# A change to a kernel

A Trainium2 kernel in raw Bass for eight cores. Each change is traced through the code before it is run; then its result is given, and at the end why.

## The inputs

From the reference program:

~~~python
kernel_name = 'mk_flamingo_gated_d1_seqx_r8_214b67'
~~~

The reference program's inputs, by name, type and shape, before any split over the cores:

~~~text
x: float32 [32, 64, 256]
ctx_2048: float32 [32, 64, 256]
g_xattn: float32 [1]
g_ffn: float32 [1]
L0_xattn_Wq: float32 [512, 64]
L0_xattn_Wkv: float32 [1024, 64]
L0_xattn_Wout: float32 [64, 512]
L0_xattn_bout: float32 [64]
L0_ffn_gate_w: float32 [8, 256]
L0_ffn_w1: float32 [8, 128, 256]
L0_ffn_w2: float32 [8, 256, 128]
L0_ffn_w3: float32 [8, 128, 256]
L0_ffn_ws1: float32 [128, 256]
L0_ffn_ws2: float32 [256, 128]
L0_ffn_ws3: float32 [128, 256]
~~~

## The kernel

This version passes the check below. Parts that the changes do not touch are left out, as marked.

~~~python
from contextlib import ExitStack
import numpy as np
import concourse.bass as bass
from concourse import mybir
F32 = mybir.dt.float32
F32R = mybir.dt.float32r
ALU = mybir.AluOpType
ACT = mybir.ActivationFunctionType
AX = mybir.AxisListType
CORES = 8
P = 128
B_ALL, C, N = 32, 64, 256
B = B_ALL // CORES
HEADS, DH = 8, 64
E_ROUTED, INTER = 8, 128
EXPERTS = E_ROUTED + 1
D = N
PAIRS = B // 2
TOK = B * C
JB = N // P
DB = D // P
EPS = 1e-5
LAG = 2
SECONDS_AFTER = {4: [0], 5: [1], 6: [2, 3], 7: [4], 8: [5, 6], 9: [7], 10: [8]}
SPLIT_AFTER = {4: [2], 5: [3, 4], 6: [5], 7: [6]}
ADDED_AFTER = {3: [0], 4: [1], 5: [2], 6: [3], 7: [4], 8: [5, 6]}
LATE = EXPERTS - 2
EARLY = 4
BUSY = {"start": 18, "products": 3, "keys": 2, "tokens": 1}
G_BUFS = LAG + 1
SPLIT_IN = {1: [0], 2: [1], 3: [2], 4: [3], 5: [4, 5], 6: [6], 7: []}
LOW_IN = {1: [], 2: [0, 1], 3: [], 4: [2, 3], 5: [4, 5], 6: [], 7: [6]}
AT_ONCE = 1
W_COLS = 2 * DB * INTER + D
UC = C + 1
K_ID, K_EARLIER = 0, P
K_GATE = K_EARLIER + E_ROUTED ** 2
K_BO = K_GATE + 2
K_ROUTE = K_BO + 1
K_COLS = K_ROUTE + DB * E_ROUTED
HALF = HEADS // 2
HALVES, DUOS = 2 * B, 4 * B
LAST = B - 1
TURNS = range(1, HALVES)
STEP = C // 2
MAX_ROWS = C + STEP + 1
COLS = 64
GROUPS = [(0, 1, 2), (3, 4, 5), (6, 7)]
LAST_GROUPS = [(0, 1), (2, 3), (4,), (5,), (6,), (7,)]
NG = len(GROUPS)
LAST_BANKS = NG * LAST + len(LAST_GROUPS) - 2
RING_PAIRS = 3
def uses_in(n):
    scores, maxima, keys = -n % RING_PAIRS, (1 - n) % RING_PAIRS, (2 - n) % RING_PAIRS
    other = [("V", (n + 1) // 2, keys)] if n % 2 else [("Y", 0, keys)] if n == HALVES - 2 else []
    if n == 1:
        uses = [("S", 2 * n + 3, maxima), ("G", n + 2, keys), ("P", 2 * n + 1, scores), ("S", 2 * n + 4, maxima), *other, ("M", n + 1, scores)]
    elif n == HALVES - 1:
        uses = [("P", 2 * n, scores), ("X", 0, maxima), ("P", 2 * n + 1, scores)]
    else:
        uses = [("P", 2 * n, scores), ("G", n + 2, keys), ("S", 2 * n + 3, maxima), ("M", n + 1, maxima if n == HALVES - 2 else scores if other else keys)]
        uses += [*other, ("S", 2 * n + 4, maxima), ("P", 2 * n + 1, scores)]
    many = {"P": DUOS, "S": 2 * HALVES, "G": HALVES, "V": B, "M": HALVES, "Y": 1, "X": 1}
    return [((use, i), pair) for use, i, pair in uses if i < many[use] and (use, i) not in HEAD]
HEAD = {("G", 0): 0, ("S", 0): 1, ("S", 1): 2, ("G", 1): 0, ("P", 0): 1, ("M", 0): 2, ("S", 2): 0, ("P", 1): 1, ("S", 3): 2,
        ("G", 2): 0, ("M", 1): 1, ("S", 4): 1, ("P", 2): 2}
PAIRS_USED = [*HEAD.items()] + [use for n in TURNS for use in uses_in(n)]
RING, PAIR_OF = [[used[k] for used in PAIRS_USED] for k in range(2)]
RING_AT = {use: n for n, use in enumerate(RING)}
EARLIER = [max((m for m in range(n) if PAIR_OF[m] == PAIR_OF[n]), default=None) for n in range(len(RING))]
def groups_of(b):
    return GROUPS if b < LAST else LAST_GROUPS
def group_of(b, h):
    grp = [h in heads for heads in groups_of(b)].index(True)
    return groups_of(b)[grp], NG * b + grp
def normed(m):
    return m + 1 if m < NG * LAST else NG * LAST + LAST_GROUPS[m - NG * LAST][-1] + 1
def shape_constants():
    k = np.zeros((P, K_GATE), np.float32)
    k[:, K_ID:K_ID + P] = np.eye(P)
    k[:, K_EARLIER:K_GATE] = np.tri(E_ROUTED, k=-1).reshape(-1)
    return k
def need(eng, sem, value):
    if value > 0:
        eng.wait_ge(sem, value)
def build(nc, wqk, wvo, small, xc, xres, w_all, out):
    with ExitStack() as stack:
        def sb(name, shape, dt=F32):
            return stack.enter_context(nc.sbuf_tensor(name, shape, dt))
        def sem(name):
            return stack.enter_context(nc.semaphore(name))
# ... lines 92 to 101 left out
        nl = sb("nl", [P, HEADS, C], F32R)
        tg = sb("tg", [P, 2])
        tgb = sb("tgb", [P, 1])
        warm = sb("warm", [P, 1])
# ... lines 106 to 118 left out
        xl = [sb(f"xl{b}", [P, N], F32R) for b in range(B)]
        ch = [None] + [sb(f"ch{b}", [P, N], F32R) for b in range(1, B)]
        cl = [None] + [sb(f"cl{b}", [P, N], F32R) for b in range(1, B)]
        kh = [sb(f"kh{q}", [P, 2, N], F32R) for q in range(3)]
        kl = [sb(f"kl{q}", [P, 2, N], F32R) for q in range(3)]
# ... lines 124 to 157 left out
        ring_banks = stack.enter_context(nc.psum_tensor("ring_banks", [P, RING_PAIRS, 2, 512], F32))
        pa_banks = stack.enter_context(nc.psum_tensor("pa_banks", [P, 2, 512], F32))
        pa = [pa_banks[:, t, :] for t in range(2)]
        phu = [ring_banks[:, 2, 0, :], ring_banks[:, 2, 1, :], ring_banks[:, 0, 1, :], ring_banks[:, 1, 1, :]]
        def gate_of(e):
            return phu[e % len(phu)][:, 0:TOK]
        def up_of(e):
            return phu[(e + (e == EXPERTS - 1)) % len(phu)][:, TOK:2 * TOK]
        def hidden_of(e):
            return {LATE: phu[3][:, 0:TOK], EXPERTS - 1: phu[0][:, TOK:2 * TOK]}[e] if e >= LATE else g[e % G_BUFS][:, :]
        def by_tokens(e):
            return phu[e].rearrange("p (t m i) -> p t m i", t=PAIRS, i=INTER)
        def by_pairs(t):
            return t.rearrange("p (t i) -> p t i", t=PAIRS)
        def gate_and_up(e):
            return [by_tokens(e)[:, :, m, :] for m in range(2)] if e < EARLY else [by_pairs(gate_of(e)), by_pairs(up_of(e))]
        py = [pa, [ring_banks[:, q, 0, :] for q in range(2)]]
        def result_of(e, t):
            return (phu[2 + t] if e == LATE else py[t][min(e, LATE) % 2])[:, 0:D]
        mprod = ring_banks[:, 2, :, 0:HEADS // 4 * C].rearrange("p i (k c) -> p i k c", c=C)
        nprod = pa_banks[:, :, 0:HEADS // 2 * C].rearrange("p o (k c) -> p o k c", c=C)
        wvo_in, small_in, x0_in, c0_in, xc1_in, xc_in, xr_in = (sem(f"{n}_in") for n in ("wvo", "small", "x0", "c0", "xc1", "xc", "xr"))
        wqk_in = [sem(f"wqk_in{i}") for i in range(2)]
# ... lines 181 to 184 left out
        mz_done = sem("mz_done")
        tanh_done = sem("tanh_done")
        tg_done = sem("tg_done")
        mprod_done = sem("mprod_done")
# ... lines 189 to 192 left out
        nf_done = sem("nf_done")
        first_values = sem("first_values")
        nh_done = sem("nh_done")
        nl_done = sem("nl_done")
# ... lines 197 to 206 left out
        ring_filled = sem("ring_filled")
        kh_done = sem("kh_done")
        kl_done = sem("kl_done")
        u_done = sem("u_done")
        max_done = sem("max_done")
        mi_done = sem("mi_done")
        first_maxima = sem("first_maxima")
        first_in = sem("first_in")
        exp_done = sem("exp_done")
        av_filled = sem("av_filled")
        rz_done = sem("rz_done")
# ... lines 218 to 259 left out
        def rows_of(g):
            return slice(C * g, C * g + C)
        def ring_of(use, i):
            return ring_banks[:, PAIR_OF[RING_AT[use, i]], :, :]
        def filled(eng, use, i):
            eng.wait_ge(ring_filled, RING_AT[use, i] + 1)
        def turned_rows(t):
            return ring_banks[:, 0, 1, 0:D].rearrange("p (d i) -> p d i", i=P) if t < PAIRS - 1 else pa_banks[:, 0:DB, 0:P]
        def by_duos(t):
            return t[:, :, :].rearrange("r (i p g) c -> r p i (g c)", p=2, g=2)
        def by_halves(t):
            return t.rearrange("r p (i g) c -> r p i (g c)", g=2)
        def w1_of(w, m, db):
            return w[:, (m * DB + db) * INTER:(m * DB + db + 1) * INTER]
        def w13_of(w, db):
            return w[:, 0:2 * DB * INTER].rearrange("p (m d i) -> p d m i", m=2, i=INTER)[:, db, :, :]
        def split_of(e):
            return (glo_early, e + 1) if e < EARLY else (glo_done, e - EARLY + 1) if e < LATE else (glo_late, e - LATE + 1)
        def w2_of(w):
            return w[:, 2 * DB * INTER:]
        def sums_bank(m):
            return ring_banks[:, m - LAST_BANKS, 0, :] if m >= LAST_BANKS else pa[m % 2]
        def group_units(t, heads):
            return t[:, 0:len(heads) * JB * UC].rearrange("p (k c) -> p k c", c=UC)
        def sums_of(t):
            return pa[1][:, N:2 * N] if t == PAIRS - 1 else ring_of("Y", t)[:, 0, 0:N]
        def logits_of(t):
            return ring_banks[:, 1, 0, E_ROUTED * t:E_ROUTED * (t + 1)]
        first_rows = ring_banks[0:MAX_ROWS, 0, :, N:N + JB * C]
        ZEROS = 3 + 2
        SEL = 1 + 4
# ... lines 291 to 312 left out
        def _(pe):
            def keep_busy(times, banks):
                for _ in range(times):
                    pe.matmul(banks[0:1, 0, 0:N], zeros[:, :], zeros[:, :].broadcast_to([P, N]), start=True, stop=True)
            def key_projections(i):
                pe.wait_ge(wqk_in[i], 16)
                for k in range(2 * i, 2 * i + 2):
                    for odd in range(2):
                        rows = rows_of(odd)
                        mm = pe.matmul(mprod[rows, i, k - 2 * i, :], wqk_s[rows, k, 0:C], wqk_s[rows, k, C:2 * C], start=True, stop=True)
                mm.then_inc(mprod_done, 1)
            def value_projections():
                pe.wait_ge(wvo_in, 16)
                for k in range(HEADS // 2):
                    for to in range(2):
                        for odd in range(2):
                            rows = rows_of(odd)
                            mm = pe.matmul(nprod[rows_of(to), odd, k, :], wvo_s[rows, k, 0:C], wvo_s[rows, k, C:2 * C], start=True, stop=True)
                mm.then_inc(nprod_done, 1)
            order = iter(RING)
            def ring(use, i):
                if (use, i) not in RING_AT:
                    return
                assert next(order) == (use, i)
                turn = RING_AT[use, i]
                if EARLIER[turn] is not None:
                    last, j = RING[EARLIER[turn]]
                    pe.wait_ge(*{"P": (exp_done, j + 1), "S": (max_done, j + 1), "G": (kl_done, j + 1), "V": (u_done, j + 1),
                                 "M": (mi_done, j + 1), "Y": (res_done, j + 1), "X": (xt_done, j + 1)}[last])
                product = {"P": duo_scores, "S": hi_scores, "G": keys, "V": values, "M": max_rows, "Y": turn_sums, "X": turn_tokens}[use]
                product(ring_of(use, i), i).then_inc(ring_filled, 1)
            def keys(banks, m):
                b, i = divmod(m, 2)
                if m == 0:
                    keep_busy(BUSY["products"], banks)
                if b == 0:
                    pe.wait_ge(mf_done, i + 1)
                    pe.wait_ge(c0_in, 16)
                    for p in range(2):
                        rows = rows_of(p)
                        heads = mf[rows, 2 * i:2 * i + 2, :].rearrange("r k c -> r (k c)")
                        mm = pe.matmul(banks[:, p, 0:N], heads, xc_s[rows, 0, 1, :], start=True, stop=True)
                    return mm
                pe.wait_ge(ml_done, 1)
                pe.wait_ge(ch_done, b)
                for step, (w, moving) in enumerate(((mh, ch), (ml, ch), (mh, cl))):
                    if step == 2:
                        pe.wait_ge(cl_done, b)
                    for p in range(2):
                        rows = rows_of(p)
                        heads = w[rows, 2 * i:2 * i + 2, :].rearrange("r k c -> r (k c)")
                        mm = pe.matmul(banks[:, p, 0:N], heads, moving[b][rows, :], start=(step == 0), stop=(step == 2))
                return mm
            def values(banks, b):
                pe.wait_ge(nh_done, 1)
                pe.wait_ge(cl_done, b)
                for step, (rows_t, w) in enumerate(((ch, nh), (cl, nh), (ch, nl))):
                    if step == 2:
                        pe.wait_ge(nl_done, 1)
                    for jb in range(JB):
                        rows = rows_of(jb)
                        mm = pe.matmul(banks[:, jb, :], rows_t[b][rows, P * jb:P * jb + P], w[rows, :, :].rearrange("r h c -> r (h c)"),
                                       start=(step == 0), stop=(step == 2))
                return mm
            def values_at_once():
                pe.wait_ge(nf_done, 1)
                for jb in range(JB):
                    rows = rows_of(jb)
                    mm = pe.matmul(pa[jb], xc_s[rows, 0, 1, P * jb:P * jb + P], nf[rows, :, :].rearrange("r h c -> r (h c)"), start=True, stop=True)
                mm.then_inc(first_values, 1)
            def hi_scores(banks, s):
                m, p = divmod(s, 2)
                b = m // 2
                if s == 0:
                    keep_busy(BUSY["keys"], banks)
                pe.wait_ge(kh_done, m + 1)
                pe.wait_ge(xh_done, b + 1)
                if s == 1:
                    pe.wait_ge(mf_done, 2)
                for ib in range(JB):
                    for g in range(2):
                        rows = rows_of(g)
                        mm = pe.matmul(banks[:, g, N * ib:N * ib + N], xh[b][rows, P * ib:P * ib + P], kh[m % 3][rows, p, :],
                                       start=(ib == 0), stop=(ib == JB - 1))
                return mm
            def turned_maxima(out, of):
                for ib in range(JB):
                    for s in range(2):
                        rows = rows_of(s)
                        mm = pe.matmul(out[:, s, C * ib:C * ib + C], of[rows, ib, 0:MAX_ROWS], ident_r[rows, C * s:C * s + C], start=True, stop=True)
                return mm
            def max_rows(banks, m):
                pe.wait_ge(max_done, 2 * (m + 1))
                return turned_maxima(banks[0:MAX_ROWS, :, 0:JB * C], nmax[m % 2])
            def first_max_rows():
                pe.wait_ge(max_done, 1)
                pe.wait_ge(kh_done, 2)
                pe.wait_ge(consts_done, 1)
                pe.wait_ge(zero_done, ZEROS)
                turned_maxima(first_rows, nmax_first).then_inc(first_maxima, 1)
            def duo_products(banks, d):
                m, p = divmod(d, 2)
                b = m // 2
                pe.wait_ge(kl_done, m + 1)
                pe.wait_ge(xl_done, b + 1)
                for step, (w, moving) in enumerate(((kh, xh), (kl, xh), (kh, xl))):
                    for jb in range(JB):
                        for g in range(2):
                            rows = rows_of(g)
                            pe.matmul(banks[:, g, N * jb:N * jb + N], w[m % 3][rows, p, P * jb:P * jb + P], moving[b][rows, :],
                                      start=(step == 0 and jb == 0), stop=False)
            def duo_scores(banks, d):
                m, p = divmod(d, 2)
                if d not in (0, 2):
                    duo_products(banks, d)
                if d == 0:
                    pe.wait_ge(sel_done, SEL)
                    pe.wait_ge(first_in, 1)
                else:
                    pe.wait_ge(mi_done, m + 1)
                rows_in = mx_first if d == 0 else mx[m % 2]
                for g in range(2):
                    rows = rows_of(g)
                    mm = pe.matmul(banks[:, g, :].rearrange("j (b i) -> j b i", i=N), sel[rows, p, :],
                                   rows_in[rows, :].unsqueeze(1).broadcast_to([C, JB, N]), start=False, stop=True)
                return mm
            def weighted(d):
                if not 0 <= d < DUOS:
                    return
                b, k = divmod(d, 4)
                pe.wait_ge(exp_done, d + 1)
                if k == 0:
                    pe.wait_ge(u_done, b + 1)
                for g in range(2):
                    h = 2 * k + g
                    heads, m = group_of(b, h)
                    if h == heads[0] and 2 <= m < LAST_BANKS:
                        pe.wait_ge(norm_done, normed(m - 2))
                    units = group_units(sums_bank(m), heads)
                    for ib in range(JB):
                        for jb in range(JB):
                            for q in range(0, P, COLS):
                                mm = pe.matmul(units[q:q + COLS, JB * heads.index(h) + ib, :], ex[d % 4][:, g, jb, P * ib + q:P * ib + q + COLS], u[b % 2][:, jb, h, :],
                                               start=(jb == 0), stop=(jb == JB - 1))
                    mm.then_inc(av_filled, 1)
            def turn_sums(banks, t):
                for p in range(2):
                    pe.wait_ge(acc_done[p], t + 1)
                for ib in range(JB):
                    mm = pe.transpose(sums_of(t)[:, P * ib:P * ib + P], acc[t][:, ib, :, :].rearrange("p b c -> p (b c)"), kst[:, K_ID:K_ID + P])
                return mm
            def residual_tokens(t):
                pe.wait_ge(xr_done, 1)
                pe.wait_ge(norm_done, normed(LAST_BANKS - 2))
                pe.matmul(sums_of(t), kst[:, K_ID:K_ID + P], xr[:, t, :], start=True, stop=False)
            def add_sums(t):
                pe.wait_ge(acc_done[0], t + 1)
                pe.wait_ge(norm_done, NG * LAST + HEADS)
                for ib in range(JB):
                    mm = pe.matmul(sums_of(t)[:, P * ib:P * ib + P], acc[t][:, ib, :, :].rearrange("p b c -> p (b c)"), kst[:, K_ID:K_ID + P],
                                   start=False, stop=(ib == JB - 1))
                return mm
            def turn_tokens(banks, t):
                for db in range(DB):
                    pe.wait_ge(tn_done, DB * t + db + 1)
                    mm = pe.transpose(turned_rows(t)[:, db, :], tn[:, t, P * db:P * db + P], kst[:, K_ID:K_ID + P])
                    if db < DB - 1:
                        mm.then_inc(turn_filled, 1)
                return mm
            def route(t):
                pe.wait_ge(xt_done, t + 1)
                for db in range(DB):
                    gate_t = kst[:, K_ROUTE + E_ROUTED * db:K_ROUTE + E_ROUTED * (db + 1)]
                    mm = pe.matmul(logits_of(t), xt[:, db, P * t:P * t + P], gate_t, start=(db == 0), stop=(db == DB - 1))
                return mm
            def hidden_by_tokens(e, t):
                cols, products = slice(P * t, P * t + P), by_tokens(e)[:, t, :, :]
                pe.wait_ge(wl_done, e + 1)
                if e == 2 and t < PAIRS - 1:
                    pe.wait_ge(xt_done, 1)
                for db in range(DB):
# ... lines 494 to 500 left out
            def turn_hidden(e):
                pe.wait_ge(g_done, e + 1)
                for t in range(PAIRS):
                    mm = pe.transpose(phu[e][:, P * t:P * t + P], g[e % G_BUFS][:, P * t:P * t + P], kst[:, K_ID:K_ID + P])
                mm.then_inc(hidden_turned, 1)
            def first(e):
                pe.wait_ge(wl_done, e + 1)
                if e - len(phu) in range(EARLY):
                    pe.wait_ge(glo_early, e - len(phu) + 1)
                else:
                    need(pe, g_done, e - len(phu) + 1 + (e == EXPERTS - 1))
                for m, bank_ in enumerate((gate_of(e), up_of(e))):
# ... lines 513 to 515 left out
                    for db in range(DB):
                        mm = pe.matmul(bank_, w1_of(w_hi[e], m, db), xtl[:, db, :], start=False, stop=(db == DB - 1))
                    if e == EXPERTS - 1 and m == 0:
                        mm.then_inc(gate_filled, 1)
                mm.then_inc(hu_filled, 1)
            pe.wait_ge(nothing_done, 1)
            keep_busy(BUSY["start"], ring_of("G", 0))
            key_projections(0)
            ring("G", 0)
            key_projections(1)
            ring("S", 0)
            ring("S", 1)
            ring("G", 1)
            value_projections()
            first_max_rows()
            pe.wait_ge(max_done, 1)
            duo_products(ring_of("P", 0), 0)
            ring("P", 0)
            values_at_once()
            ring("M", 0)
            ring("S", 2)
            ring("P", 1)
            ring("S", 3)
            ring("G", 2)
            weighted(0)
            ring("M", 1)
            pe.wait_ge(max_done, 4)
            duo_products(ring_of("P", 2), 2)
            ring("S", 4)
            ring("P", 2)
            for n in TURNS:
                if n > 1:
                    ring("P", 2 * n)
                if n == 1:
                    ring("S", 2 * n + 3)
                    weighted(1)
                    ring("G", n + 2)
                    ring("P", 2 * n + 1)
                    ring("S", 2 * n + 4)
                    ring("V", 1)
                    weighted(2)
                    ring("M", n + 1)
                    continue
                ring("G", n + 2)
                ring("S", 2 * n + 3)
                weighted(2 * n - 1)
                if n < HALVES - 1:
                    weighted(2 * n)
                ring("M", n + 1)
                if n % 2:
                    ring("V", (n + 1) // 2)
                if n == HALVES - 2:
                    ring("Y", 0)
                if n == HALVES - 1:
                    ring("X", 0)
                ring("S", 2 * n + 4)
                ring("P", 2 * n + 1)
            weighted(DUOS - 2)
            weighted(DUOS - 1)
            residual_tokens(PAIRS - 1)
            hidden_by_tokens(0, 0)
            add_sums(PAIRS - 1).then_inc(ring_filled, 1)
            for e in range(1, EARLY - 1):
                hidden_by_tokens(e, 0)
            route(0)
            keep_busy(BUSY["tokens"], pa_banks)
            turn_tokens(None, PAIRS - 1).then_inc(ring_filled, 1)
            hidden_by_tokens(EARLY - 1, 0)
            def second(e):
                pe.wait_ge(*split_of(e))
                if e == 0:
                    pe.wait_ge(lg_done, 1)
                for t in range(PAIRS):
                    if e != LATE:
                        need(pe, (y2_done[0], ys_done)[t], min(e, LATE) - 1)
                    rows, y = slice(P * t, P * t + P), result_of(e, t)
                    pe.matmul(y, gh[e % G_BUFS][:, rows], w2_of(w_hi[e]), start=True, stop=False)
                    pe.matmul(y, gh[e % G_BUFS][:, rows], w2_of(w_lo[e]), start=False, stop=False)
                    mm = pe.matmul(y, gl[e % G_BUFS][:, rows], w2_of(w_hi[e]), start=False, stop=True)
                    mm.then_inc(y2_filled[t], 1)
            for e in range(EARLY):
# ... lines 597 to 604 left out
                for done in SECONDS_AFTER[e]:
                    second(done)
                if e - LAG < EARLY:
                    turn_hidden(e - LAG)
        @block.scalar
        def _(act):
            def context_high(b):
                act.wait_ge(*((xc1_in, 16) if b == 1 else (xc_in, 16)))
                act.activation(ch[b][:, :], xc_s[:, b, 1, :], ACT.Copy).then_inc(ch_done, 1)
            def key_weights(i):
                act.wait_ge(mprod_done, i + 1)
                act.activation(mf[:, 2 * i:2 * i + 2, :], mprod[:, i, :, :], ACT.Copy).then_inc(mf_done, 1)
            def value_weights():
                act.wait_ge(nprod_done, 1)
                act.activation(by_duos(nf), by_halves(nprod), ACT.Copy).then_inc(nf_done, 1)
            def keys_high(m):
                if not 0 <= m < HALVES:
                    return
                filled(act, "G", m)
                act.activation(kh[m % 3][:, :, :], ring_of("G", m)[:, :, 0:N], ACT.Copy).then_inc(kh_done, 1)
            def max_in(m):
                if not 0 <= m < HALVES:
                    return
                filled(act, "M", m)
                if m < 2:
                    act.wait_ge(mz_done, m + 2)
                act.activation(mx[m % 2][0:MAX_ROWS, :].rearrange("r (b s i) -> r b s i", s=2, i=C),
                               ring_of("M", m)[0:MAX_ROWS, :, 0:JB * C].rearrange("r s (b i) -> r b s i", i=C), ACT.Copy).then_inc(mi_done, 1)
            def first_max_in():
                act.wait_ge(first_maxima, 1)
                act.wait_ge(mz_done, 1)
                act.activation(mx_first[0:MAX_ROWS, :].rearrange("r (b s i) -> r b s i", s=2, i=C),
                               first_rows.rearrange("r s (b i) -> r b s i", i=C), ACT.Copy).then_inc(first_in, 1)
            def expo(d):
                if not 0 <= d < DUOS:
                    return
                filled(act, "P", d)
                need(act, av_filled, 2 * (d - 4) + 2)
                act.activation(ex[d % 4][:, :, :, :].rearrange("j g b i -> j g (b i)"), ring_of("P", d), ACT.Exp).then_inc(exp_done, 1)
            def values_out(b):
                if b >= B:
                    return
                if b == 0:
                    act.wait_ge(first_values, 1)
                else:
                    filled(act, "V", b)
                need(act, av_filled, HEADS * (b - 1))
                act.wait_ge(tanh_done, 1)
                act.activation(u[b % 2][:, :, :, 0:C], (pa_banks[:, :, :] if b == 0 else ring_of("V", b)).rearrange("p b (h c) -> p b h c", c=C), ACT.Copy, scale=tg[:, 0:1]).then_inc(u_done, 1)
            def weights_high(e):
                act.wait_ge(w_in[e], 16)
                act.activation(w_hi[e][:, :], w_raw[e][:, :], ACT.Copy).then_inc(wh_done, 1)
            def turned_high(t):
                if t < PAIRS - 1:
                    filled(act, "X", t)
                    act.activation(xth[:, :, P * t:P * t + P], turned_rows(t), ACT.Copy).then_inc(xth_done, DB)
                    return
                for db in range(DB):
                    act.wait_ge(*((turn_filled, (DB - 1) * t + db + 1) if db < DB - 1 else (ring_filled, len(RING) + 2)))
                    act.activation(xth[:, db, P * t:P * t + P], turned_rows(t)[:, db, :], ACT.Copy).then_inc(xth_done, 1)
            def turned(t):
                act.wait_ge(xtl_done, DB * (t + 1))
                act.activation(xt[:, :, P * t:P * t + P], turned_rows(t), ACT.Copy).then_inc(xt_done, 1)
            act.dma_start(xc_s[:, 0, 0, :], xc[:, 0, 0, :]).then_inc(x0_in, 16)
            act.dma_start(xc_s[:, 0, 1, :], xc[:, 0, 1, :]).then_inc(c0_in, 16)
            key_weights(0)
            keys_high(0)
            key_weights(1)
            act.wait_ge(mf_done, 2)
            act.activation(mh[:, :, :], mf[:, :, :], ACT.Copy).then_inc(mh_done, 1)
            keys_high(1)
            value_weights()
            first_max_in()
            act.wait_ge(small_in, 16)
            act.activation(tg[:, :], kst[:, K_GATE:K_GATE + 2], ACT.Tanh).then_inc(tanh_done, 1)
            expo(0)
            max_in(0)
            context_high(1)
            values_out(0)
            expo(1)
            keys_high(2)
            max_in(1)
            act.wait_ge(nf_done, 1)
            act.activation(nh[:, :, :], nf[:, :, :], ACT.Copy).then_inc(nh_done, 1)
            for n in TURNS:
                expo(2 * n)
                keys_high(n + 2)
                if n % 2 and (n + 3) // 2 < B:
                    context_high((n + 3) // 2)
                if n == 1:
                    expo(2 * n + 1)
                    values_out(1)
                    max_in(n + 1)
                    weights_high(0)
                    continue
                for e in SPLIT_IN[n]:
                    weights_high(e)
                max_in(n + 1)
                if n % 2:
                    values_out((n + 1) // 2)
                if n == HALVES - 1:
                    turned_high(0)
                expo(2 * n + 1)
            turned(0)
            for e in range(HALVES - 1, EXPERTS):
                weights_high(e)
            act.activation(warm[:, :], tg[:, 0:1], ACT.Silu).then_inc(table_done, 1)
            act.wait_ge(bnt_done, PAIRS)
            act.activation(x1[:, PAIRS - 1, :], sums_of(PAIRS - 1), ACT.Copy).then_inc(res_done, 1)
            turned_high(PAIRS - 1)
            turned(PAIRS - 1)
            def silu(e):
                act.wait_ge(*((hu_filled, e + 1) if e < EXPERTS - 1 else (gate_filled, 1)))
                need(act, g_done, e - 1)
                act.activation(by_pairs(hs[e % 2][:, :]), gate_and_up(e)[0], ACT.Silu).then_inc(silu_done, 1)
            def hidden_high(e):
                act.wait_ge(*((hidden_turned, e + 1) if e < EARLY else (g_done, e + 1)))
                need(act, y2_filled[1], e - G_BUFS + 1)
                act.activation(gh[e % G_BUFS][:, :], phu[e][:, 0:TOK] if e < EARLY else hidden_of(e), ACT.Copy).then_inc(ghi_done, 1)
            def result_out(e):
                act.wait_ge(y2_filled[1], e + 1)
                act.wait_ge(comb_done, 1)
                need(act, y2_done[1], e - 1)
                act.activation(ys[e % 2][:, :], result_of(e, 1), ACT.Copy, scale=comb[:, 1, e:e + 1]).then_inc(ys_done, 1)
            for e in range(EARLY):
                silu(e)
# ... lines 731 to 745 left out
        def _(dve):
# ... lines 747 to 750 left out
            def stats(b):
                dve.wait_ge(*((x0_in, 16) if b == 0 else (xc1_in, 16) if b == 1 else (xc_in, 16)))
                dve.bn_stats(bn6[:, b, :], xc_s[:, b, 0, :]).then_inc(bn_done, 1)
            def aggregate(b):
                dve.wait_ge(bn_done, b + 1)
                dve.bn_aggr(mv[:, b, :], bn6[:, b, :]).then_inc(stats_done, 1)
            def norm_high(b):
                dve.wait_ge(rstd_done, min(b + 1, 3))
                dve.tensor_scalar(xh[b][:, :], xc_s[:, b, 0, :], mv[:, b, 0:1], rstd[:, b:b + 1], ALU.subtract, ALU.mult).then_inc(xh_done, 1)
            def norm_full(b):
                dve.tensor_scalar(xn[b][:, :], xc_s[:, b, 0, :], mv[:, b, 0:1], rstd[:, b:b + 1], ALU.subtract, ALU.mult).then_inc(xn_done, 1)
            def keys_low(m):
                if not 0 <= m < HALVES:
                    return
                if m == 1:
                    dve.wait_ge(first_in, 1)
                dve.wait_ge(kh_done, m + 1)
                dve.tensor_tensor(kl[m % 3][:, :, :], ring_of("G", m)[:, :, 0:N], kh[m % 3][:, :, :].bitcast(F32), ALU.subtract).then_inc(kl_done, 1)
            def maxima(s):
                if not 0 <= s < 2 * HALVES:
                    return
                m, p = divmod(s, 2)
                filled(dve, "S", s)
                to = nmax_first if s == 0 else nmax[m % 2]
                columns = to[:, :, :].rearrange("i b (g p c) -> i g b p c", p=2, c=STEP)[:, :, :, p, 0]
                dve.tensor_reduce(columns, ring_of("S", s).rearrange("i g (b j) -> i g b j", j=N), AX.X, ALU.max, negate=True).then_inc(max_done, 1)
            def denominators(b, grp):
                heads, m = groups_of(b)[grp], NG * b + grp
                dve.wait_ge(av_filled, HEADS * b + heads[-1] + 1)
                at = JB * heads[0]
                dve.reciprocal(rz[:, b, at:at + JB * len(heads)], group_units(sums_bank(m), heads)[:, :, C]).then_inc(rz_done, 1)
            def divide(b, grp):
                heads, m = GROUPS[grp], NG * b + grp
                dve.wait_ge(rz_done, m + 1)
                need(dve, acc_done[b % 2], b // 2)
                units, at = JB * len(heads), JB * heads[0]
                dve.tensor_tensor(o[b % 2].rearrange("p h b c -> p (h b) c")[:, at:at + units, :], group_units(sums_bank(m), heads)[:, :, 0:C],
                                  rz[:, b, at:at + units].unsqueeze(2).broadcast_to([P, units, C]), ALU.mult).then_inc(norm_done, 1)
            def divide_and_add(grp):
                heads, m = groups_of(LAST)[grp], NG * LAST + grp
                dve.wait_ge(rz_done, m + 1)
                for h in heads:
                    need(dve, norm_done, NG * LAST + h if h > 0 else 0)
                    for ib in range(JB):
                        unit, at = JB * heads.index(h) + ib, JB * h + ib
                        total, part, rest = acc[LAST // 2][:, ib, LAST % 2, :], group_units(sums_bank(m), heads)[:, unit, 0:C], rz[:, LAST, at:at + 1]
                        if h == 0:
                            ins = dve.tensor_scalar(total, part, rest, None, ALU.mult)
                        else:
                            ins = dve.scalar_tensor_tensor(out=total, in0=part, scalar=rest, in1=total, op0=ALU.mult, op1=ALU.add)
                    ins.then_inc(norm_done, 1)
            def normalized(d):
                if not 0 <= d < DUOS:
                    return
                b, k = divmod(d, 4)
                if b < LAST:
                    if k > 0:
                        denominators(b, k - 1)
                        divide(b, k - 1)
                else:
                    for grp, heads in enumerate(LAST_GROUPS):
                        if heads[-1] // 2 == k:
                            denominators(b, grp)
                            divide_and_add(grp)
            def residual(t):
                filled(dve, "Y", t)
                dve.wait_ge(xr_done, 1)
                dve.tensor_tensor(x1[:, t, :], sums_of(t), xr[:, t, :], ALU.add).then_inc(res_done, 1)
            def token_stats(t):
                if t < PAIRS - 1:
                    dve.wait_ge(res_done, t + 1)
                else:
                    dve.wait_ge(ring_filled, len(RING) + 1)
                dve.bn_stats(bn6t[:, t, :], x1[:, t, :] if t < PAIRS - 1 else sums_of(t)).then_inc(bnt_done, 1)
                dve.wait_ge(bnt_done, t + 1)
                dve.bn_aggr(mvt[:, t, :], bn6t[:, t, :]).then_inc(statt_done, 1)
            def token_norm(t):
                dve.wait_ge(res_done, t + 1)
                dve.wait_ge(rstdt_done, t + 1)
                for db in range(DB):
                    cols = slice(P * db, P * db + P)
                    dve.tensor_scalar(tn[:, t, cols], x1[:, t, cols], mvt[:, t, 0:1], rstdt[:, t:t + 1], ALU.subtract, ALU.mult).then_inc(tn_done, 1)
            def turned_low(t):
                cols = slice(P * t, P * t + P)
                if t < PAIRS - 1:
                    dve.wait_ge(xth_done, DB * (t + 1))
                    dve.tensor_tensor(xtl[:, :, cols], turned_rows(t), xth[:, :, cols].bitcast(F32), ALU.subtract).then_inc(xtl_done, DB)
                    return
                for db in range(DB):
                    dve.wait_ge(xth_done, DB * t + db + 1)
                    dve.tensor_tensor(xtl[:, db, cols], turned_rows(t)[:, db, :], xth[:, db, cols].bitcast(F32), ALU.subtract).then_inc(xtl_done, 1)
            def logits_out():
                dve.wait_ge(ring_filled, len(RING) + 3)
                dve.tensor_copy(logit[:, :, :].rearrange("p t e -> p (t e)"), ring_banks[:, 1, 0, 0:PAIRS * E_ROUTED]).then_inc(lg_done, 1)
# ... lines 845 to 848 left out
            keys_low(0)
            maxima(0)
            maxima(1)
            keys_low(1)
            stats(1)
            aggregate(1)
            maxima(2)
            maxima(3)
            norm_high(1)
            keys_low(2)
            maxima(4)
            for n in TURNS:
# ... lines 861 to 888 left out
                if n == 4:
                    dve.wait_ge(tanh_done, 1)
                    dve.tensor_tensor(tgb[:, :], tg[:, 0:1], kst[:, K_BO:K_BO + 1], ALU.mult).then_inc(tg_done, 1)
                    dve.tensor_copy(comb[:, :, 0], tg[:, 1:2].broadcast_to([P, PAIRS])).then_inc(tg_done, 1)
            normalized(DUOS - 2)
            normalized(DUOS - 1)
# ... lines 895 to 897 left out
            def hidden_up(e):
                dve.wait_ge(silu_done, e + 1)
                if e == EXPERTS - 1:
                    dve.wait_ge(hu_filled, e + 1)
                if e >= G_BUFS:
                    dve.wait_ge(*split_of(e - G_BUFS))
                dve.tensor_tensor(by_pairs(hidden_of(e)), by_pairs(hs[e % 2][:, :]), gate_and_up(e)[1], ALU.mult).then_inc(g_done, 1)
            def hidden_low_early(e):
                dve.wait_ge(ghi_done, e + 1)
                dve.tensor_tensor(gl[e % G_BUFS][:, :], phu[e][:, 0:TOK], gh[e % G_BUFS][:, :].bitcast(F32), ALU.subtract).then_inc(glo_early, 1)
            def add_expert(e, t):
                dve.wait_ge(y2_filled[t], e + 1)
                need(dve, y2_done[t], e)
                dve.scalar_tensor_tensor(out=x1[:, t, :], in0=result_of(e, t), scalar=comb[:, t, e:e + 1], in1=x1[:, t, :],
                                         op0=ALU.mult, op1=ALU.add).then_inc(y2_done[t], 1)
            def over_experts(t):
                return t[:, :].unsqueeze(2).broadcast_to([P, PAIRS, E_ROUTED])
            def hidden_low_late(e):
                dve.wait_ge(ghi_done, e + 1)
                dve.tensor_tensor(gl[e % G_BUFS][:, :], hidden_of(e), gh[e % G_BUFS][:, :].bitcast(F32), ALU.subtract).then_inc(glo_late, 1)
# ... lines 918 to 968 left out
        def _(pool):
# ... lines 970 to 981 left out
            def rstd_of(bs, at):
                pool.wait_ge(stats_done, bs.stop)
                pool.tensor_tensor(ve[:, bs], mv[:, bs, 1], eps[:, bs], ALU.add).then_inc(ve_done, 1)
                pool.wait_ge(ve_done, at + 2)
                pool.tensor_tensor(rstd[:, bs], ve[:, bs], minus_half[:, bs], ALU.pow).then_inc(rstd_done, 1)
            def context_low(b):
                pool.wait_ge(ch_done, b)
                pool.tensor_tensor(cl[b][:, :], xc_s[:, b, 1, :], ch[b][:, :].bitcast(F32), ALU.subtract).then_inc(cl_done, 1)
            def x_low(b):
                pool.wait_ge(xn_done, b + 1)
                pool.wait_ge(xh_done, b + 1)
                pool.tensor_tensor(xl[b][:, :], xn[b][:, :], xh[b][:, :].bitcast(F32), ALU.subtract).then_inc(xl_done, 1)
            def weights_low(e):
                pool.wait_ge(wh_done, e + 1)
                pool.tensor_tensor(w_lo[e][:, :], w_raw[e][:, :], w_hi[e][:, :].bitcast(F32), ALU.subtract).then_inc(wl_done, 1)
            def add_first_heads(b):
                pool.wait_ge(norm_done, NG * b + 2)
                s = o[b % 2].rearrange("p h b c -> p h (b c)")
                pool.tensor_tensor(s[:, 0:3, :], s[:, 0:3, :], s[:, 3:6, :], ALU.add).then_inc(add_done, 1)
                pool.wait_ge(add_done, 2 * b + 1)
                pool.tensor_tensor(s[:, 0, :], s[:, 0, :], s[:, 2, :], ALU.add).then_inc(add_done, 1)
            def add_last_heads(b):
                pool.wait_ge(norm_done, NG * (b + 1))
                pool.wait_ge(add_done, 2 * (b + 1))
                pool.tensor_tensor(o[b % 2][:, 0:2, :, :], o[b % 2][:, 0:2, :, :], o[b % 2][:, HEADS - 2:HEADS, :, :], ALU.add).then_inc(two_done, 1)
                pool.wait_ge(two_done, b + 1)
                pool.tensor_tensor(acc[b // 2][:, :, b % 2, :], o[b % 2][:, 0, :, :], o[b % 2][:, 1, :, :], ALU.add).then_inc(acc_done[b % 2], 1)
            def residual_x():
                pool.wait_ge(xr_in, 16)
                pool.wait_ge(tg_done, 1)
                pool.tensor_tensor(xr[:, :, :].rearrange("p t d -> p (t d)"), xr[:, :, :].rearrange("p t d -> p (t d)"),
                                   tgb[:, :].broadcast_to([P, PAIRS * D]), ALU.add).then_inc(xr_done, 1)
            def token_rstd(t):
                pool.wait_ge(statt_done, t + 1)
                pool.tensor_tensor(vet[:, t:t + 1], mvt[:, t, 1:2], eps[:, 0:1], ALU.add).then_inc(vet_done, 1)
                pool.wait_ge(vet_done, t + 1)
                pool.tensor_tensor(rstdt[:, t:t + 1], vet[:, t:t + 1], minus_half[:, 0:1], ALU.pow).then_inc(rstdt_done, 1)
            rstd_of(slice(0, 1), 1)
            x_low(0)
            pool.wait_ge(small_in, 16)
            pool.tensor_scalar(ident_r[:, :], kst[:, K_ID:K_ID + P], 1.0, None, ALU.mult).then_inc(consts_done, 1)
            pool.wait_ge(mh_done, 1)
            pool.tensor_tensor(ml[:, :, :], mf[:, :, :], mh[:, :, :].bitcast(F32), ALU.subtract).then_inc(ml_done, 1)
# ... lines 1025 to 1056 left out
            def hidden_low(e):
                pool.wait_ge(ghi_done, e + 1)
                need(pool, y2_filled[1], e - G_BUFS + 1)
                pool.tensor_tensor(gl[e % G_BUFS][:, :], g[e % G_BUFS][:, :], gh[e % G_BUFS][:, :].bitcast(F32), ALU.subtract).then_inc(glo_done, 1)
            def add_result(e):
                pool.wait_ge(ys_done, e + 1)
                need(pool, y2_done[1], e)
                pool.tensor_tensor(x1[:, 1, :], x1[:, 1, :], ys[e % 2][:, :], ALU.add).then_inc(y2_done[1], 1)
# ... lines 1065 to 1073 left out
def kernel(**inputs):
    from concourse import bacc
    from concourse.bass_utils import run_bass_kernel_spmd
    def get(name):
        return np.ascontiguousarray(inputs[name])
    def by_pairs(w):
        return w.reshape(HEADS // 2, P, C).transpose(1, 0, 2)
# ... lines 1081 to 1089 left out
    shared = {
        "wqk": np.concatenate([wk, by_pairs(wq)], axis=2), "wvo": np.concatenate([wv, wo_t], axis=2),
        "small": np.concatenate([shape_constants(), np.tile(gates, (P, 1)), np.concatenate([bout, bout])[:, None], gate_t], axis=1),
# ... lines 1093 to 1095 left out
    def of_core(core):
        xs, cs = (t[B * core:B * core + B].transpose(1, 0, 2) for t in (x, ctx))
        rows = np.stack([xs, cs], axis=2)
        tokens = x[B * core:B * core + B].reshape(PAIRS, P, N).transpose(1, 0, 2)
        own = {"xc": np.concatenate([rows, rows]), "xres": tokens}
        return {f"in_{k}": np.ascontiguousarray(a) for k, a in (shared | own).items()}
# ... lines 1102 to 1104 left out
    args = [nc.dram_tensor(f"in_{k}", arrays[0][f"in_{k}"].shape, F32, kind="ExternalInput").ap() for k in names]
    out = nc.dram_tensor("out", (P, PAIRS, N), F32, kind="ExternalOutput").ap()
# ... lines 1107 to 1110 left out
~~~

## The check

Each version is built for the chip and then run in the instruction-level simulator with its race detector on. The run must end, and the outputs must be finite and agree with the reference within bounds. A version can fail by a data race, a semaphore race, a deadlock, NaN or inf, wrong values, a read of memory that it has not written, or a refusal by the build. The simulator fills memory that was never written with NaN and refuses most reads of bytes that still belong to an earlier tile.

## Change 1, to the kernel above

~~~diff
--- before.py
+++ after.py
@@ -52,15 +52,15 @@
 RING_PAIRS = 3
 def uses_in(n):
     scores, maxima, keys = -n % RING_PAIRS, (1 - n) % RING_PAIRS, (2 - n) % RING_PAIRS
-    other = [("V", (n + 1) // 2, keys)] if n % 2 else [("Y", 0, keys)] if n == HALVES - 2 else []
+    other = [("Y", 0, keys)] if n == HALVES - 2 else []
     if n == 1:
-        uses = [("S", 2 * n + 3, maxima), ("G", n + 2, keys), ("P", 2 * n + 1, scores), ("S", 2 * n + 4, maxima), *other, ("M", n + 1, scores)]
+        uses = [("S", 2 * n + 3, maxima), ("G", n + 2, keys), ("V", n - 1, keys), ("P", 2 * n + 1, scores), ("S", 2 * n + 4, maxima), ("M", n + 1, scores)]
     elif n == HALVES - 1:
         uses = [("P", 2 * n, scores), ("X", 0, maxima), ("P", 2 * n + 1, scores)]
     else:
-        uses = [("P", 2 * n, scores), ("G", n + 2, keys), ("S", 2 * n + 3, maxima), ("M", n + 1, maxima if n == HALVES - 2 else scores if other else keys)]
+        uses = [("P", 2 * n, scores), ("G", n + 2, keys), ("V", n - 1, keys), ("S", 2 * n + 3, maxima), ("M", n + 1, maxima if other else keys)]
         uses += [*other, ("S", 2 * n + 4, maxima), ("P", 2 * n + 1, scores)]
-    many = {"P": DUOS, "S": 2 * HALVES, "G": HALVES, "V": B, "M": HALVES, "Y": 1, "X": 1}
+    many = {"P": DUOS, "S": 2 * HALVES, "G": HALVES, "V": 2 * LAST, "M": HALVES, "Y": 1, "X": 1}
     return [((use, i), pair) for use, i, pair in uses if i < many[use] and (use, i) not in HEAD]
 HEAD = {("G", 0): 0, ("S", 0): 1, ("S", 1): 2, ("G", 1): 0, ("P", 0): 1, ("M", 0): 2, ("S", 2): 0, ("P", 1): 1, ("S", 3): 2,
         ("G", 2): 0, ("M", 1): 1, ("S", 4): 1, ("P", 2): 2}
@@ -68,6 +68,10 @@
 RING, PAIR_OF = [[used[k] for used in PAIRS_USED] for k in range(2)]
 RING_AT = {use: n for n, use in enumerate(RING)}
 EARLIER = [max((m for m in range(n) if PAIR_OF[m] == PAIR_OF[n]), default=None) for n in range(len(RING))]
+def beside_keys(v):
+    return ("G", v + 3) in RING_AT
+def values_done(b, half):
+    return 1 + (2 * (b - 1) + half + 1 if b > 0 else 0)
 def groups_of(b):
     return GROUPS if b < LAST else LAST_GROUPS
 def group_of(b, h):
@@ -335,11 +339,13 @@
                     return
                 assert next(order) == (use, i)
                 turn = RING_AT[use, i]
-                if EARLIER[turn] is not None:
+                if EARLIER[turn] is not None and not (use == "V" and beside_keys(i)):
                     last, j = RING[EARLIER[turn]]
-                    pe.wait_ge(*{"P": (exp_done, j + 1), "S": (max_done, j + 1), "G": (kl_done, j + 1), "V": (u_done, j + 1),
+                    pe.wait_ge(*{"P": (exp_done, j + 1), "S": (max_done, j + 1), "G": (kl_done, j + 1), "V": (u_done, j + 2),
                                  "M": (mi_done, j + 1), "Y": (res_done, j + 1), "X": (xt_done, j + 1)}[last])
-                product = {"P": duo_scores, "S": hi_scores, "G": keys, "V": values, "M": max_rows, "Y": turn_sums, "X": turn_tokens}[use]
+                    if last == "V" and beside_keys(j):
+                        pe.wait_ge(kl_done, j + 4)
+                product = {"P": duo_scores, "S": hi_scores, "G": keys, "V": half_values, "M": max_rows, "Y": turn_sums, "X": turn_tokens}[use]
                 product(ring_of(use, i), i).then_inc(ring_filled, 1)
             def keys(banks, m):
                 b, i = divmod(m, 2)
@@ -363,7 +369,8 @@
                         heads = w[rows, 2 * i:2 * i + 2, :].rearrange("r k c -> r (k c)")
                         mm = pe.matmul(banks[:, p, 0:N], heads, moving[b][rows, :], start=(step == 0), stop=(step == 2))
                 return mm
-            def values(banks, b):
+            def half_values(banks, v):
+                b, half = v // 2 + 1, v % 2
                 pe.wait_ge(nh_done, 1)
                 pe.wait_ge(cl_done, b)
                 for step, (rows_t, w) in enumerate(((ch, nh), (cl, nh), (ch, nl))):
@@ -371,7 +378,8 @@
                         pe.wait_ge(nl_done, 1)
                     for jb in range(JB):
                         rows = rows_of(jb)
-                        mm = pe.matmul(banks[:, jb, :], rows_t[b][rows, P * jb:P * jb + P], w[rows, :, :].rearrange("r h c -> r (h c)"),
+                        heads = w[rows, HALF * half:HALF * (half + 1), :].rearrange("r h c -> r (h c)")
+                        mm = pe.matmul(banks[:, jb, N:2 * N], rows_t[b][rows, P * jb:P * jb + P], heads,
                                        start=(step == 0), stop=(step == 2))
                 return mm
             def values_at_once():
@@ -441,8 +449,8 @@
                     return
                 b, k = divmod(d, 4)
                 pe.wait_ge(exp_done, d + 1)
-                if k == 0:
-                    pe.wait_ge(u_done, b + 1)
+                if k % 2 == 0:
+                    pe.wait_ge(u_done, values_done(b, k // 2))
                 for g in range(2):
                     h = 2 * k + g
                     heads, m = group_of(b, h)
@@ -550,20 +558,19 @@
                     ring("S", 2 * n + 3)
                     weighted(1)
                     ring("G", n + 2)
+                    ring("V", n - 1)
                     ring("P", 2 * n + 1)
                     ring("S", 2 * n + 4)
-                    ring("V", 1)
                     weighted(2)
                     ring("M", n + 1)
                     continue
                 ring("G", n + 2)
+                ring("V", n - 1)
                 ring("S", 2 * n + 3)
                 weighted(2 * n - 1)
                 if n < HALVES - 1:
                     weighted(2 * n)
                 ring("M", n + 1)
-                if n % 2:
-                    ring("V", (n + 1) // 2)
                 if n == HALVES - 2:
                     ring("Y", 0)
                 if n == HALVES - 1:
@@ -641,16 +648,18 @@
                 filled(act, "P", d)
                 need(act, av_filled, 2 * (d - 4) + 2)
                 act.activation(ex[d % 4][:, :, :, :].rearrange("j g b i -> j g (b i)"), ring_of("P", d), ACT.Exp).then_inc(exp_done, 1)
-            def values_out(b):
-                if b >= B:
+            def first_values_out():
+                act.wait_ge(first_values, 1)
+                act.wait_ge(tanh_done, 1)
+                act.activation(u[0][:, :, :, 0:C], pa_banks[:, :, :].rearrange("p b (h c) -> p b h c", c=C), ACT.Copy, scale=tg[:, 0:1]).then_inc(u_done, 1)
+            def half_values_out(v):
+                if v >= 2 * LAST:
                     return
-                if b == 0:
-                    act.wait_ge(first_values, 1)
-                else:
-                    filled(act, "V", b)
+                b, half = v // 2 + 1, v % 2
+                filled(act, "V", v)
                 need(act, av_filled, HEADS * (b - 1))
-                act.wait_ge(tanh_done, 1)
-                act.activation(u[b % 2][:, :, :, 0:C], (pa_banks[:, :, :] if b == 0 else ring_of("V", b)).rearrange("p b (h c) -> p b h c", c=C), ACT.Copy, scale=tg[:, 0:1]).then_inc(u_done, 1)
+                act.activation(u[b % 2][:, :, HALF * half:HALF * (half + 1), 0:C],
+                               ring_of("V", v)[:, :, N:2 * N].rearrange("p b (h c) -> p b h c", c=C), ACT.Copy, scale=tg[:, 0:1]).then_inc(u_done, 1)
             def weights_high(e):
                 act.wait_ge(w_in[e], 16)
                 act.activation(w_hi[e][:, :], w_raw[e][:, :], ACT.Copy).then_inc(wh_done, 1)
@@ -680,7 +689,7 @@
             expo(0)
             max_in(0)
             context_high(1)
-            values_out(0)
+            first_values_out()
             expo(1)
             keys_high(2)
             max_in(1)
@@ -693,15 +702,14 @@
                     context_high((n + 3) // 2)
                 if n == 1:
                     expo(2 * n + 1)
-                    values_out(1)
+                    half_values_out(n - 1)
                     max_in(n + 1)
                     weights_high(0)
                     continue
+                half_values_out(n - 1)
                 for e in SPLIT_IN[n]:
                     weights_high(e)
                 max_in(n + 1)
-                if n % 2:
-                    values_out((n + 1) // 2)
                 if n == HALVES - 1:
                     turned_high(0)
                 expo(2 * n + 1)
~~~

### Trace

1. Hunks in order.
 - `uses_in`: V now has six uses (`2 * LAST`), always in the `keys` pair right after G. M moves to `keys` unless n is 6.
 - New helpers `beside_keys` and `values_done`.
 - `ring`: skips the earlier-use wait for V beside G. After V the wait is `u_done >= j+2`, plus `kl_done >= j+4` if beside keys.
 - `half_values`: writes columns N:2N of both banks of the pair, four heads.
 - `weighted`: waits on `u_done` at k 0 and 2.
 - PE turns: `ring("V", n - 1)` follows `ring("G", n + 2)`.
 - ACT: `values_out` is split into `first_values_out` and `half_values_out(v)`, and its calls move.

2. Ring order against PE calls.
 - n=1 lists S5, G3, V0, P3, S6, M2, and PE issues the same.
 - n=2 lists P4, G4, V1, S7, M3, S8, P5, and PE issues the same.
 - n=6: G8 is filtered out. What remains is P12, V5, S15, M7, Y0, P13, and PE matches.
 - n=7: V6 is not in `RING_AT`, so `ring` returns. P14, X0, P15 match.
 The assertion `next(order) == (use, i)` therefore holds.

3. Pairs.
 - n=1 has scores 2, maxima 0, keys 1, so G3 and V0 use pair 1, P3 and M2 pair 2, S6 pair 0.
 - n=2 has scores 1, maxima 2, keys 0. P4 in pair 1 follows V0 and waits for `u_done >= 2` and `kl_done >= 4`, which are V0's copy and keys_low(3).
 - M3 in pair 0 follows V1 and waits for `u_done >= 3` and `kl_done >= 5`.
 - n=3: M4 is in pair 2 after V2. P8 in pair 2 at n=4 waits for `mi_done >= 5`.
 - n=6: V5 is in pair 2. `("G", 8)` is absent, so it waits for the last user S14, `max_done >= 15`. Y0 then waits for `u_done >= 7`, and there are 1+6 increments.
 Reuse of a pair after V is covered.

4. Does ACT and PE waiting form a cycle?
 - ACT at n=1 does expo(2), keys_high(3), context_high(2), expo(3), half_values_out(0), max_in(2). PE fills P2, G3, V0, P3, M2 with nothing in between that needs V0's copy.
 - At n=2 `weighted(4)` needs `values_done(1,0)` = 2, already given in ACT's n=1. `weighted(6)` needs 3, given by V1 in n=2.
 - V2's copy into u[0] needs `av_filled >= 8`. weighted(3) at n=2 supplies it, before V2 at n=3.
 - V4's copy needs 16, which weighted(7) at n=4 supplies.
 - Context: V2 needs `cl_done >= 2`, which G4 already leans on. V4 likewise has ch3 from ACT's n=3.
 No cycle shows. The DVE turn body (lines 861 to 888) is left out, so its exact order is not checked.

5. Values. V's four heads of 64 columns fill exactly 256 columns, N:2N of a 512-column bank. `u[..., HALF*half:HALF*(half+1), 0:C]` receives four heads, and the source view `p b (h c)` has h=4. The operands agree in shape. `values_done(0, ·)` is 1, covering all of batch 0. The dropped `tanh_done` wait is closed by the one in `first_values_out`, earlier on the same ACT queue, and tg itself was complete once that wait passed.

6. Does V's `start=True` spoil G's result beside it? The Trainium skill's PSUM page says that `first_mm` clears bits over the bank, not data, and G's accumulation ended before it on PE's in-order matmuls. G's numbers survive. The two jb products sit in different banks, so neither clears the other's open group.

7. Are the bank accesses ordered? G3 writes `ring_of("G", 3)`, pair 1, both banks, columns 0:256, then increments `ring_filled`. ACT's `keys_high(3)` waits only `filled(act, "G", m)` and reads both banks. PE next issues V0. The new condition `not (use == "V" and beside_keys(i))` removes the only ring wait. `half_values` then waits for `nh_done >= 1`, `cl_done >= 1` and `nl_done >= 1`. The first comes from ACT before the turns, and the second depends on context_high(1). Neither they nor anything in V0 name `kh_done >= 4` or `kl_done >= 4`. nl's producer is left out, but it is a single weight split with count 1, and cannot guard later turns.

8. So PE may write columns 256:512 of banks (1,0) and (1,1) on all 128 partitions while ACT copies columns 0:256 of the same banks, and then while DVE's `keys_low(3)` subtracts from them. Bytes are disjoint, but the Trainium skill's PSUM page says that two engines on the same bank and quadrant collide even at disjoint columns, and asks for ordering by bank.

9. Could some other chain close it? V1 repeats the case: G4, then V1 on pair 0, with `nh_done`, `nl_done` already met and `cl_done >= 1` long met. ACT's keys_high(4) begins exactly when G4 completes, which is when V1's six matmuls stream. No printed wait orders them. The `kl_done >= j+4` wait sits on the use after V, which is too late.

10. A second exposure: V1's completion lets ACT read columns N:2N in `half_values_out(1)`. ACT has done keys_high(4) by then, and DVE's `keys_low(4)` waits only for `kh_done >= 5`. ACT and DVE may read the same bank together, and again nothing orders them.

11. Does the base code treat this as a hazard? `first_max_rows` writes columns beside G1 in pair 0, and waits for `kh_done >= 2` first. `keys_low(1)` waits for `first_in` before reading. Those waits protect no shared bytes, only the shared banks. The last expert also moves its up product to another bank because silu starts at `gate_filled`. The changed code has no equivalent of either.

12. Weighing: ring order, counts, shapes and accumulation all hold. The fault is the unordered PE write of V beside G's banks while ACT, then DVE, read them. It is met from turn 1 or 2 onward and falls where G's completion starts both sides. The forecast is a PSUM bank conflict reported as a data race. The remaining doubt is whether the detector goes by bank or by byte.

Verdict before the run: it fails with a data race (chance of passing: 13 in 100).

### Result

The version failed with a data race.

~~~text
PsumBankConflict: PSUM bank conflict (core 0): Activation READ(ring_banks) and the earlier PE WRITE(ring_banks) both use PSUM bank 2, partitions 0-31, and nothing orders them: the earlier instruction is PE instruction #180 and engine Activation is only synchronized with PE instructions through #175.
Prior Instruction I-328 :  PE Matmult wait:S[nl_done]>=1 out=[dt.float32@ring_banks_set+1280:[[3072, 128], [1, 256]]] in=[dt.float32r@nl_set:[[512, 64], [1, 256]], dt.float32r@ch1_set:[[256, 64], [1, 128]]] start_tensor_calc=False stop_tensor_calc=True tile_size=(64, 128) tile_position=(0, 0) 
Current Instruction I-1335 : ACT Activation wait:S[ring_filled]>=15 out=[dt.float32r@kh0_set:[[512, 128], [1, 512]]] in=[dt.float32@ring_banks_set+1024:[[3072, 128], [512, 2], [1, 256]], 0, 1, 0] func=ActivationFunctionType.Copy  update:S[kh_done]++1
~~~

## Trying a fix

Step 7 found it: `start_tensor_calc=False`, `nl_set` and `ch1_set` mark Matmult I-328 as V0's last product; I-1335, with `ring_filled>=15` and `kh0_set`, is `keys_high(3)` reading G3 in that bank. V must wait for `kl_done`, at a place `keys_low` cannot depend on.

~~~diff
--- before.py
+++ after.py
@@ -55,9 +55,9 @@
     other = [("Y", 0, keys)] if n == HALVES - 2 else []
     if n == 1:
-        uses = [("S", 2 * n + 3, maxima), ("G", n + 2, keys), ("V", n - 1, keys), ("P", 2 * n + 1, scores), ("S", 2 * n + 4, maxima), ("M", n + 1, scores)]
+        uses = [("S", 2 * n + 3, maxima), ("G", n + 2, keys), ("P", 2 * n + 1, scores), ("S", 2 * n + 4, maxima), ("V", n - 1, keys), ("M", n + 1, scores)]
     elif n == HALVES - 1:
         uses = [("P", 2 * n, scores), ("X", 0, maxima), ("P", 2 * n + 1, scores)]
     else:
-        uses = [("P", 2 * n, scores), ("G", n + 2, keys), ("V", n - 1, keys), ("S", 2 * n + 3, maxima), ("M", n + 1, maxima if other else keys)]
+        uses = [("P", 2 * n, scores), ("G", n + 2, keys), ("S", 2 * n + 3, maxima), ("V", n - 1, keys), ("M", n + 1, maxima if other else keys)]
         uses += [*other, ("S", 2 * n + 4, maxima), ("P", 2 * n + 1, scores)]
     many = {"P": DUOS, "S": 2 * HALVES, "G": HALVES, "V": 2 * LAST, "M": HALVES, "Y": 1, "X": 1}
@@ -340,5 +340,5 @@
                 assert next(order) == (use, i)
                 turn = RING_AT[use, i]
-                if EARLIER[turn] is not None and not (use == "V" and beside_keys(i)):
+                if EARLIER[turn] is not None:
                     last, j = RING[EARLIER[turn]]
                     pe.wait_ge(*{"P": (exp_done, j + 1), "S": (max_done, j + 1), "G": (kl_done, j + 1), "V": (u_done, j + 2),
@@ -559,16 +559,16 @@
                     weighted(1)
                     ring("G", n + 2)
-                    ring("V", n - 1)
                     ring("P", 2 * n + 1)
                     ring("S", 2 * n + 4)
+                    ring("V", n - 1)
                     weighted(2)
                     ring("M", n + 1)
                     continue
                 ring("G", n + 2)
-                ring("V", n - 1)
                 ring("S", 2 * n + 3)
                 weighted(2 * n - 1)
                 if n < HALVES - 1:
                     weighted(2 * n)
+                ring("V", n - 1)
                 ring("M", n + 1)
                 if n == HALVES - 2:
~~~

V0 to V4 now wait for `kl_done` of the G before them, which also follows `kh_done`, so both reads of G end before V writes and before ACT reads V. The risk is a deadlock through the left-out DVE turn. V therefore comes after S and both `weighted` calls, where the base already waited for `kl_done` in even turns; ring list and PE calls move alike. A pass is likely. Chance of passing: 83 in 100.

The patched version passed the check.

The run confirms the wait and order together (simulator only; not run on a chip). It cures the fault for V0 to V4 and gives up V's overlap with the reads of G. The calls were moved on a guess at the left-out DVE turn; no run shows the moves were needed. "V0's last product" is its fifth of six (jb 0). "Both `weighted` calls" fails at n=1: V0 precedes `weighted(2)`. "In even turns" holds at n 2 and 4, not 6.

## Why change 1 failed

The rule comes from the Trainium skill's PSUM page and from the message: accesses by two engines to one bank and quadrant must be ordered, even where their columns are disjoint.

Before the change, V1 sat behind `kl_done >= 4`, V2 behind `kl_done >= 6` and V3 behind `kl_done >= 8`. Each of these counts also follows the `kh_done` of the same G, so both readers were finished.

A chip could be harmed: the page reports `PSUM_COLLISION`, status 1004 and mostly wrong reads when such accesses overlap (this kernel: not run).

The trace in hindsight. Steps 7 and 8 decided it: the skipped wait, then one bank with disjoint columns. Step 1 is false twice. "M moves to `keys` unless n is 6": at n=1 M2 stays in `scores`, pair 2, as step 3 has it. V "always in the `keys` pair right after G": at n=6 G8 is filtered out and V5 follows P12. Step 9's "begins exactly when G4 completes" is too strong: ACT runs `expo(4)` before `keys_high(4)`, so G4's completion alone need not start the copy. The missing order that the step finds does hold.

The result settles step 12's doubt: the detector goes by bank. It also fixes "turn 1 or 2" at turn 1. Step 10's second exposure, ACT's V copy beside DVE's `keys_low`, is real by the printed waits though no message names it. The patched version closes it too, since V is issued only after `keys_low` has counted. Steps 4 and 7 left the DVE turn body and nl's producer open; neither was needed to find the fault.

To carry over. When a change puts a second product into unused columns of a PSUM bank and drops the wait for the first product's readers, check that every other engine's access to that bank, in the 32-partition quadrants that the new matmuls write, is ordered against them. Disjoint columns do not remove the need for that order.
